# A change to a kernel

A Trainium2 kernel in raw Bass. Each change is traced through the code before it is run; then its result is given, and at the end why.

## The inputs

From the reference program:

~~~python
kernel_name = 'mk_seq_preln_d2_jaxref_r8_545c63'
~~~

The reference program's inputs, by name, type and shape:

~~~text
L0_attn_h_t: float32 [2, 1024, 128]
L0_attn_W_DQ: float32 [128, 32]
L0_attn_b_DQ: float32 [32]
L0_attn_W_UQ: float32 [32, 1024]
L0_attn_b_UQ: float32 [1024]
L0_attn_W_DKV: float32 [128, 32]
L0_attn_b_DKV: float32 [32]
L0_attn_W_UK: float32 [32, 1024]
L0_attn_b_UK: float32 [1024]
L0_attn_W_UV: float32 [32, 1024]
L0_attn_b_UV: float32 [1024]
L0_attn_W_QR: float32 [32, 256]
L0_attn_b_QR: float32 [256]
L0_attn_W_KR: float32 [128, 32]
L0_attn_b_KR: float32 [32]
L0_attn_W_O: float32 [1024, 128]
L0_attn_b_O: float32 [128]
L0_ffn_gate_w: float32 [8, 128]
L0_ffn_expert_gate: float32 [8, 352, 128]
L0_ffn_expert_up: float32 [8, 352, 128]
L0_ffn_expert_down: float32 [8, 128, 352]
L0_ffn_shared_gate: float32 [352, 128]
L0_ffn_shared_up: float32 [352, 128]
L0_ffn_shared_down: float32 [128, 352]
L1_attn_w_qkv: float32 [128, 384]
L1_attn_w_out: float32 [128, 128]
L1_ffn_Wr: float32 [128, 8]
L1_ffn_br: float32 [8]
L1_ffn_W1: float32 [8, 128, 128]
L1_ffn_b1: float32 [8, 128]
L1_ffn_W2: float32 [8, 128, 128]
L1_ffn_b2: float32 [8, 128]
~~~

## The kernel

This version passes the check below. Parts that the changes do not touch are left out, as marked.

~~~python
from contextlib import ExitStack
import numpy as np
import concourse.bass as bass
from concourse import mybir
ALU = mybir.AluOpType
ACT = mybir.ActivationFunctionType
AX_X = mybir.AxisListType.X
F32 = mybir.dt.float32
F32R = mybir.dt.float32r
BF16 = mybir.dt.bfloat16
I32 = mybir.dt.int32
P = 128
D = 128
B, S = 2, 1024
T = B * S
NT = T // P
TS = S // P
CH = 512
NCH = T // CH
TC = CH // P
EPS = 1e-5
H0, DK, DC, DR = 8, 128, 32, 32
NZ = 3 * DC + 2
NZM = NZ + 2
# ... lines 25 to 31 stand in the diff
FM = [128, 128, 96]
WCOLS = 2 * F0 + 3 * D
TOPK = 2
NB = TS * TOPK + E0 - 1
QUAD = 4
NQ = -(-NB // QUAD)
QUADS = [min(QUAD, NB - QUAD * g) for g in range(NQ)]
# ... lines 39 to 43 left out
HG = 4
U1 = B * (H1 // HG)
RS = 32
# ... lines 47 to 50 left out
for c in range(S // CH):
    j0 = c * TC
    ST1 += [(c, ((j, 0, CH),)) for j in range(j0 + 1)]
# ... lines 54 to 62 stand in the diff
        parts = [((i0, 0, P), (i0 + 2, P, 3 * P)), ((i0 + 1, 0, 2 * P),), ((i0 + 3, 0, CH),)]
# ... lines 64 to 80 left out
        self.sem, self.n = sem, 0
# ... lines 82 to 85 left out
def build(nc, d, out):
    with ExitStack() as ctx:
        def sb(name, shape, dt=F32):
            return ctx.enter_context(nc.sbuf_tensor(name, shape, dt))
        def sem(name):
# ... lines 91 to 101 stand in the diff
                  for n in ("to_experts", "of_experts"))
        xnT = sb("xnT", [P, T])
        stats = sb("stats", [P, NT, 6])
        mv = sb("mv", [P, NT, 2])
        lnv = sb("lnv", [P, 5, NT])
        ident = sb("ident", [P, P])
# ... lines 108 to 111 left out
        ones = sb("ones", [P, P])
# ... lines 113 to 117 left out
        e0, e1, e2 = H0 * 65, H0 * (65 + NZ), H0 * (65 + NZ + DC + 1)
        uk = early[:, 0:e0].rearrange("p (h n) -> p h n", h=H0)
        uq = early[:, e0:e1].rearrange("p (h n) -> p h n", h=H0)
        uv = early[:, e1:e2].rearrange("p (h n) -> p h n", h=H0)
# ... lines 122 to 139 stand in the diff
        key_stack1 = [stacks[:, i * HG * S:(i + 1) * HG * S].rearrange("p (r n) -> p r n", r=HG) for i in range(2)]
        query_stack1 = [cq[:, i * S:(i + 1) * S] for i in range(2)]
        cT = sb("cT", [P, 2, CH])
# ... lines 143 to 148 left out
        mx = [sb(f"mx{i}", [P, HG * TS]) for i in range(2)]
        mx_part = [sb(f"mx_part{i}", [P, HG * TS]) for i in range(2)]
        pt = sb("pt", [P, 8, CH])
        rden = sb("rden", [P, HG * TC])
        big = sb("big", [P, 2, TS, B, D])
# ... lines 154 to 175 left out
        qstage = [sb(f"qstage{i}", [P, TS, HG, RS], F32R) for i in range(2)]
# ... lines 177 to 182 stand in the diff
        norm = sb("norm", [P, 4, TC])
# ... lines 184 to 200 left out
        proj_in, zmap_in, vo_in = map(sem, ("proj_in", "zmap_in", "vo_in"))
        consts = sem("consts")
        identr_ok, ones_ok, fixed = sem("identr_ok"), sem("ones_ok"), sem("fixed")
        rows_fixed = sem("rows_fixed")
        ln_stats, ln_aggr, ln_var, ln_root, ln_step, ln_xn, ln_turn, ln_xT = map(
            sem, ("ln_stats", "ln_aggr", "ln_var", "ln_root", "ln_step", "ln_xn", "ln_turn", "ln_xT"))
# ... lines 207 to 219 stand in the diff
        x_load, y_store = ([sem(f"{n}{i}") for i in range(2)] for n in ("x_load", "y_store"))
        x_turn, xs_hi_ok, xs_lo_ok = map(sem, ("x_turn", "xs_hi_ok", "xs_lo_ok"))
        bg_mm, bu_mm, bsilu, bh_done, bh_turn, bh_T, by_mm, by_ok = map(
            sem, ("bg_mm", "bu_mm", "bsilu", "bh_done", "bh_turn", "bh_T", "by_mm", "by_ok"))
# ... lines 224 to 231 left out
        s1_mm, max1_done, m1_split, m1_turn, m1_rows = map(
            sem, ("s1_mm", "max1_done", "m1_split", "m1_turn", "m1_rows"))
        st1_mm, exp1_done, pv1_mm, ctx1_out = map(sem, ("st1_mm", "exp1_done", "pv1_mm", "ctx1_out"))
# ... lines 235 to 243 stand in the diff
        def _(sp):
# ... lines 245 to 266 left out
            for b in range(B):
                rows = xs[b].rearrange("(p r) n -> p (r n)", p=P)
# ... lines 269 to 271 left out
            def load(q):
# ... lines 273 to 277 left out
                rows = xs[b][g * QUAD * P:(g * QUAD + QUADS[g]) * P, :].rearrange("(k p) n -> p k n", p=P)
                sp.dma_start(blocks[:, q % 2, 0:QUADS[g], :], rows).then_inc(x_load[q % 2], 16)
            def store(q):
                b, g = q // NQ, q % NQ
                sp.wait_ge(by_ok, b * NB + g * QUAD + QUADS[g])
                rows = ys[b][g * QUAD * P:(g * QUAD + QUADS[g]) * P, :].rearrange("(k p) n -> p k n", p=P)
# ... lines 284 to 299 left out
        @block.gpsimd
# ... lines 301 to 307 stand in the diff
            nc.gpsimd.memset(mstage[:, :, :, 3 * DC:NZ].bitcast(F32), 1.0).then_inc(rows_fixed, 1)
# ... lines 309 to 358 stand in the diff
                                        ALU.subtract).then_inc(w_lo_ok, 1)
# ... lines 360 to 429 left out
        def _(act):
            def copy(dst, src):
                return nc.scalar.activation(dst, src, ACT.Copy)
# ... lines 433 to 462 left out
            def first_ckv(b):
                act.wait_ge(ckv_mm, b + 1)
                copy(ckv[:, :, b, 0:DC], ps[:, CKV_BANK, b * TS * DC:(b + 1) * TS * DC]
                     .rearrange("p (t n) -> p t n", n=DC)).then_inc(ckv_done, 1)
# ... lines 467 to 495 stand in the diff
                v = ps[:, PREP_BANKS[g], 0:4 * NZ].rearrange("p (h n) -> p h n", n=NZ)
                copy(zmap[0:DC, 4 * g:4 * g + 4, :], v[0:DC]).then_inc(prep_done, 1)
                copy(zmap[64:65, 4 * g:4 * g + 4, :], v[64:65]).then_inc(prep_done, 1)
# ... lines 499 to 520 left out
            first_ckv(1)
# ... lines 522 to 547 stand in the diff
            def gate_exps(b):
                act.wait_ge(gate_sub, b + 1)
                nc.scalar.activation(g8[:, 1, b * TS:(b + 1) * TS], g8[:, 0, b * TS:(b + 1) * TS], ACT.Exp).then_inc(gate_exp, 1)
            def shared_silu(c):
                for f in range(3):
                    n, m = 3 * c + f, FM[f]
                    act.wait_ge(eg_mm, n + 1)
# ... lines 555 to 573 stand in the diff
            shared_silu(0)
# ... lines 575 to 584 left out
            def front_qkv(c, t):
                i, b, bank = c % 2 * TC + t, c // 2, ps[:, FRONT_BANK, :]
# ... lines 587 to 624 left out
            def stack(u, pp, n):
                act.wait_ge(stack_turn, u * 4 + (n + 1))
                cols = slice(n // 2 * CH, (n // 2 + 1) * CH)
# ... lines 628 to 710 left out
        def _(pe):
            mm = nc.tensor.matmul
# ... lines 713 to 737 left out
            def first_z(k):
                h, c = k % HP, k // HP
# ... lines 740 to 844 stand in the diff
                ins = mm(ps[0:65, PREP_BANKS[g], r * NZ:(r + 1) * NZ], uk[:, h, :], uq[:, h, :], start=True, stop=True)
                if r == 3:
                    ins.then_inc(prep_mm, 1)
# ... lines 848 to 853 left out
            pe.wait_ge(prep_done, 4)
            pe.wait_ge(rows_fixed, N_ROWS_FIRST)
# ... lines 856 to 863 stand in the diff
                    first_z(2)
# ... lines 865 to 887 left out
                if n == 23:
                    make_z(1, 0, None)
                if n == 26:
# ... lines 891 to 939 stand in the diff
                    ins = nc.tensor.transpose(ps[:, XNT1_BANKS[c], t * P:(t + 1) * P], xn[:, c * TC + t, :], ident[:])
                ins.then_inc(ln_turn, 1)
# ... lines 942 to 978 left out
            pe.wait_ge(wm_in, 16)
# ... lines 980 to 986 stand in the diff
            pe.wait_ge(o_add, NCH)
# ... lines 988 to 1157 left out
                def piece(k, n):
                    if s and n < MX1_STEP[k]:
                        scores_max1(u + 1, 1 - pp, MX1_UPTO[k] - MX1_STEP[k] + n, False)
# ... lines 1161 to 1272 left out
        def _(dve):
# ... lines 1274 to 1304 left out
            def layer_norm(k, ready):
# ... lines 1306 to 1322 left out
                v.tensor_scalar(lnv[:, 3, :], lnv[:, 1, :], -0.5, 1.5, ALU.mult, ALU.add).then_inc(ln_step, 1)
                dve.wait_ge(ln_step, s + 4)
                v.tensor_tensor(lnv[:, 4, :], lnv[:, 2, :], lnv[:, 3, :], ALU.mult).then_inc(ln_step, 1)
# ... lines 1326 to 1332 stand in the diff
                cols, bank = slice(c * CH, (c + 1) * CH), CQ_BANKS[c]
                dve.wait_ge(cq_hi, c + 1)
                v.scalar_tensor_tensor(out=cq[DC:2 * DC, cols], in0=ps[DC:2 * DC, bank, :], scalar=bdq[DC:2 * DC, 0:1],
                                       in1=cq[DC:2 * DC, cols].bitcast(F32), op0=ALU.add,
                                       op1=ALU.subtract).then_inc(cq_lo, 1)
            def z_lo_part(u, pp, k):
                h, c = k % HP, k // HP
# ... lines 1340 to 1411 stand in the diff
            half_rstd(0, 0)
# ... lines 1413 to 1418 left out
            half_stats(0, 3)
# ... lines 1420 to 1427 stand in the diff
                    half_rstd(0, 1)
                if n == 8:
                    z_lo_part(0, 0, 2)
                if n == 10:
                    z_lo_part(0, 0, 3)
                if n == 15:
# ... lines 1434 to 1457 stand in the diff
                half_stats(1, c)
# ... lines 1459 to 1499 left out
            def slots(b):
                ts, o = slice(b * TS, (b + 1) * TS), 2 * P * b + TS * E0
                before = ps[:, ROUTE_BANK, o:o + TS * E0].rearrange("p (t e) -> p t e", e=E0)
                total = ps[:, ROUTE_BANK, o + TS * E0:o + TS * E0 + E0]
                used, start, end = (counts[:, j, :] for j in range(3))
# ... lines 1505 to 1805 left out
    uv, uvb = heads(a["L0_attn_W_UV"], a["L0_attn_b_UV"], DK)
# ... lines 1807 to 1856 left out
~~~

## The check

Each version is built for the chip and then run in the instruction-level simulator with its race detector on. The run must end, and the outputs must be finite and agree with the reference within bounds. A version can fail by a data race, a semaphore race, a deadlock, NaN or inf, wrong values, a read of memory that it has not written, or a refusal by the build. The simulator fills memory that was never written with NaN and refuses most reads of bytes that still belong to an earlier tile. The race detector takes semaphore waits and drains, with what follows from them, as order. Queue order serves between TensorE's matmuls and transposes, except in the row-tile case below; on another engine it does not order a compute instruction's write after an earlier compute instruction's read, whatever the distance. It also counts as data races, when nothing orders them, two engines on one PSUM bank and 32-partition quadrant, reads included; two matmuls from different row tiles of one tiling mode into one bank and quadrant; and two Pool instructions in which different Q7 cores both read or both write the same 16 partitions, the cores being counted from each operand's start partition. A wait on an engine's compute instruction covers its earlier compute instructions. Most reads of SBUF or PSUM bytes last written under another tensor's name are refused, padding included.

## Change 1, to the kernel above

~~~diff
--- before.py
+++ after.py
@@ -25,7 +25,9 @@
 HP = 2
 U0 = B * H0 // HP
 UH = H0 // HP
-K0 = (S // CH) * TS
+QH = S // CH
+HQ = HP * QH
+NPAIR = TS // 2
 SCALE0 = 1.0 / float(DK + DR) ** 0.5
 E0, F0 = 8, 352
 NE = E0 + 1
@@ -54,9 +56,27 @@
     ST1 += [(c, ((j0 + 1, 0, CH - P), (j0 + 3, CH - P, P))), (c, ((j0 + 2, 0, CH - 2 * P),))]
 K1 = len(ST1)
 K1_FIRST = [c for c, _ in ST1].index(1)
-MX0 = [(h, j, c) for c in range(S // CH) for j in range(TS) for h in range(HP)]
-MX0_STEP = 3
-Z0_SECOND, CTX0_BEFORE, CTX0_FIRST, TURN0_MAX, Z0_FIRST = (0, 1), 2, 10, (11, 11, 12, 13), (14, 15)
+MX0_FIRST = [(h, j, c) for c in range(QH) for j in range(TS) for h in range(HP)]
+MX0 = [(h, j, c) for c in range(QH) for h in range(HP) for j in range(TS)]
+NMX0 = len(MX0)
+def max_slots(u):
+    here = [(0, 4), (1, 2), (2, 5), (3, 5), (4, 4)] if u else [(0, 5), (1, 4), (2, 5), (3, 5), (4, 4)]
+    slots = [[] for _ in range(TS)]
+    n = NMX0 - sum(w for _, w in here)
+    for k, w in here:
+        for i in range(w):
+            slots[k].append((u + 1, n))
+            n += 1
+    assert n == NMX0
+    for k in range(5, TS):
+        slots[k] = [(u + 2, 4 * (k - 5) + i) for i in range(4)]
+    if u:
+        slots[1] = [None, None] + slots[1]
+    return [[p if p and p[0] < U0 else None for p in row] + [None] * (5 - len(row)) for row in slots]
+MAX0_AHEAD = 9
+Z0_AT = {0: (1, 2), 1: (1, 3), 3: (2, 0), 4: (2, 1)}
+TURN0_AT = {(5, 1): 0, (6, 0): 1, (6, 1): 2, (7, 0): 3}
+DEN0_AT = {3: 0, 5: 1, 7: 2}
 MX1 = []
 for i0, c in ((0, 0), (TC, 0), (TC, 1)):
     if c * TC == i0:
@@ -91,11 +111,11 @@
             return ctx.enter_context(nc.semaphore(name))
         ps = ctx.enter_context(nc.psum_tensor("ps", [P, 8, CH], F32))
         ps_wide, ps_pair, ps_ctx, ps_misc = ps[:, 0:4, :], ps[:, 4:6, :], ps[:, 6, :], ps[:, 7, :]
-        MAX0_BANKS, TURN0_BANKS, ST0_BANKS, CTX_BANK = (0, 1, 7), (2, 3), (4, 5), 6
+        MAX0_BANKS, TURN0_BANK, DEN_BANK, ST0_BANKS, CTX_BANK = (0, 1, 7), 2, 3, (4, 5), 6
         MAX1_BANKS, ST1_BANKS, TURN1_BANK = (0, 1), (2, 3, 4, 5), 7
         MAX0_BANKS_FIRST, MAX1_BANKS_FIRST = (4, 5, 7), MAX1_BANKS + ST1_BANKS
-        PREP_BANKS, VO_BANK, CKV_BANK = (0, 1), 7, 1
-        XNT_BANKS, CQ_BANKS, KV_BANKS, TURN0_BANKS_FIRST = (4, 5, 0, 0), (6, 0, 6, 6), (7, 1, 2, 3), (4, 5, 0, 1)
+        PREP_BANKS, VO_BANK, VO_BIAS_BANK, CKV_BANK, Z0_BANKS_FIRST = (0, 1), 6, 3, 1, (2, 3)
+        XNT_BANKS, CQ_BANKS, KV_BANKS, TURN0_BANKS_FIRST = (4, 5, 0, 0), (6, 0, 6, 6), (7, 1, 2, 3), (4, 5, 2, 3)
         x = sb("x", [P, NT, D])
         xn = sb("xn", [P, NT, D])
         xs, ys = ([nc.dram_tensor(f"{n}{b}", (NB * P, D), F32, kind="Internal").ap() for b in range(B)]
@@ -122,18 +142,16 @@
         wo = early[:, e2:].rearrange("p (h n) -> p h n", h=H0)
         v1 = early[:, 0:TS * B * H1 * (DH + 1)].rearrange("p (t b h w) -> p t b h w", t=TS, b=B, h=H1)
         zmap = sb("zmap", [65, H0, NZ])
-        zcur = sb("zcur", [65, HP, NZ])
         bo = sb("bo", [1, D])
-        vo = sb("vo", [P, 2, D])
-        vo_bias = sb("vo_bias", [1, D])
+        vo = sb("vo", [P, QH, 2, D])
+        vo_bias = sb("vo_bias", [P, D])
         a0, a1 = 4 * HP * S, 4 * HP * S + T
         rounded = sb("rounded", [P, a1 + HP * TS * NZM], F32R)
         cq = rounded[:, a0:a1]
         half = sb("half", [P, T])
         kvr = half[0:65, :]
         ao = half[:].rearrange("p (t b n) -> p t b n", t=TS, b=B)
-        ckv = sb("ckv", [P, TS, B, DC + 1])
-        ckv_cur = [sb(f"ckv_cur{i}", [P, TS, DC + 1]) for i in range(2)]
+        ckv = sb("ckv", [P, TS, B, DC])
         stacks = rounded[:, 0:a0]
         key_stack, query_stack = ([stacks[:, (2 * k + i) * HP * S:(2 * k + i + 1) * HP * S]
                                    .rearrange("p (h n) -> p h n", h=HP) for i in range(2)] for k in range(2))
@@ -177,6 +195,9 @@
         blocks = kstage[1][:].bitcast(F32).rearrange("p t h w -> p (t h w)").rearrange("p (q k n) -> p q k n", q=2, k=QUAD)
         spare = qstage[1][:].rearrange("p t h w -> p (t h w)")
         xs_hi, xs_lo = [x_hi, spare[:, 0:CH]], [x_lo[:], spare[:, CH:2 * CH]]
+        pair_sum = [[t.rearrange("p (i n) -> p i n", i=HQ)[:, i, :] for i in range(HQ)]
+                    for t in (xn[:].rearrange("p t n -> p (t n)"), xnT[:])]
+        ctxT = big[:].rearrange("p a t b n -> p (a t b n)").rearrange("p (b g c n) -> p b g c n", b=B, g=2, c=QH)
         rawqk = xn[:, TC:TC + 4, :].rearrange("p a n -> p (a n)").rearrange("p (k t n) -> p k t n", k=2, t=TS)
         zero = sb("zero", [P, 1])
         gelu_first = sb("gelu_first", [1, 1])
@@ -207,13 +228,13 @@
         prep_mm, prep_done = sem("prep_mm"), sem("prep_done")
         cq_mm, cq_hi, cq_lo, kv_mm, kv_done, ckv_mm, ckv_done = map(
             sem, ("cq_mm", "cq_hi", "cq_lo", "kv_mm", "kv_done", "ckv_mm", "ckv_done"))
-        zcur_ok, cq_copied, ckv_copied, ctx_T = map(sem, ("zcur_ok", "cq_copied", "ckv_copied", "ctx_T"))
-        ctx_turn, v_copied, ctx1_T, ctx1_turn = map(sem, ("ctx_turn", "v_copied", "ctx1_T", "ctx1_turn"))
+        cq_copied, ctx_T, pair_add, den_mm, bias_add = map(sem, ("cq_copied", "ctx_T", "pair_add", "den_mm", "bias_add"))
+        v_copied, ctx1_T, ctx1_turn = map(sem, ("v_copied", "ctx1_T", "ctx1_turn"))
         v_ones = sem("v_ones")
         z_mm, z_hi, z_lo, mx_ok, mx1_ok = map(sem, ("z_mm", "z_hi", "z_lo", "mx_ok", "mx1_ok"))
         s_mm, max_done, m_split, m_turn, m_rows = map(sem, ("s_mm", "max_done", "m_split", "m_turn", "m_rows"))
         st_mm, exp_done, pv_mm, ctx_out = map(sem, ("st_mm", "exp_done", "pv_mm", "ctx_out"))
-        o_turn, o_T, o_mm, o_add = map(sem, ("o_turn", "o_T", "o_mm", "o_add"))
+        o_mm, o_add = map(sem, ("o_mm", "o_add"))
         gate_mm, gate_step, gate_exp, gate_sub = map(sem, ("gate_mm", "gate_step", "gate_exp", "gate_sub"))
         chosen_in, count_mm, slot_ok, block_ok = map(sem, ("chosen_in", "count_mm", "slot_ok", "block_ok"))
         xs_zero, scattered = sem("xs_zero"), [sem(f"scattered{b}") for b in range(B)]
@@ -235,9 +256,21 @@
         o1_turn, o1_T, o1_mm, o1_add = map(sem, ("o1_turn", "o1_T", "o1_mm", "o1_add"))
         rt_mm, rt_step, idx_ok, chosen_ok, b2_ok = map(sem, ("rt_mm", "rt_step", "idx_ok", "chosen_ok", "b2_ok"))
         f_mm, gelu_done, y_mm, y_add = map(sem, ("f_mm", "gelu_done", "y_mm", "y_add"))
-        N_CONST = 4
+        N_CONST = 3
+        def z_bank(u, k):
+            return Z0_BANKS_FIRST[k % 2] if u == 0 or (u == 1 and k < 2) else TURN0_BANK
+        def max_bank(u, n):
+            return MAX0_BANKS_FIRST[n % 3] if u == 0 else MAX0_BANKS[((u - 1) * NMX0 + n) % 3]
+        def turn_bank(u, k):
+            return TURN0_BANKS_FIRST[k] if u == 0 else TURN0_BANK
+        def pt0(k, i):
+            return pt[:, HQ * (k % 2) + i, :]
+        def ctx_rows(pp, i):
+            h, c = i // QH, i % QH
+            g = HP * ((c + pp) % 2) + h
+            return slice(DC * g, DC * (g + 1))
         XT_BANK, FRONT_BANK, ROUTE_BANK, XNT1_BANKS = 7, 6, 6, (6, 7, 7, 4)
-        N_FIXED, N_ROWS_FIRST, N_ROWS = 2, 4, 6
+        N_FIXED, N_ROWS_FIRST, N_ROWS = 1, 4, 5
         PROJ_LOADS, ZMAP_LOADS, VO_LOADS, W0_LOADS, W1_LOADS = 5, 3, 3, 7, 8
         block = ctx.enter_context(nc.Block())
         @block.sync
@@ -301,7 +334,7 @@
         def _(pool):
             nc.gpsimd.memset(kvr[64:65, :], 1.0).then_inc(rows_fixed, 1)
             pool.wait_ge(rows_fixed, 1)
-            nc.gpsimd.memset(query_stack[0][96:NZ].bitcast(F32), 1.0).then_inc(rows_fixed, 1)
+            nc.gpsimd.memset(cq[96:NZ].bitcast(F32), 1.0).then_inc(rows_fixed, 1)
             pool.wait_ge(rows_fixed, 2)
             nc.gpsimd.memset(mstage[:, :, :, 0:3 * DC].bitcast(F32), 0.0).then_inc(rows_fixed, 1)
             pool.wait_ge(rows_fixed, 3)
@@ -309,50 +342,50 @@
             pool.wait_ge(rows_fixed, 4)
             nc.gpsimd.memset(key_stack[1][96:NZM].bitcast(F32), 1.0).then_inc(rows_fixed, 1)
             pool.wait_ge(rows_fixed, 5)
-            nc.gpsimd.memset(query_stack[1][96:NZ].bitcast(F32), 1.0).then_inc(rows_fixed, 1)
-            def first_copy_cq(pp, hf):
-                src = cq[0:3 * DC, hf * CH:(hf + 1) * CH]
-                nc.gpsimd.tensor_copy(query_stack[pp][0:3 * DC, :, hf * CH:(hf + 1) * CH],
+            def copy_cq(pp, b, hf):
+                cols = slice(hf * CH, (hf + 1) * CH)
+                src = cq[0:3 * DC, b * S + hf * CH:b * S + (hf + 1) * CH]
+                nc.gpsimd.tensor_copy(query_stack[pp][0:3 * DC, :, cols],
                                       src.unsqueeze(1).broadcast_to([3 * DC, HP, CH])).then_inc(cq_copied, 1)
             def second_norm_chunk(c):
                 for t in range(c * TC, (c + 1) * TC):
                     nc.gpsimd.tensor_scalar(xn[:, t, :], x[:, t, :], mv[:, t, 0:1], lnv[:, 4, t:t + 1],
                                             ALU.subtract, ALU.mult).then_inc(ln_xn, 1)
             pool.wait_ge(cq_lo, 1)
-            first_copy_cq(0, 0)
-            pool.wait_ge(prep_done, 4)
-            pool.wait_ge(zmap_in, 16 * ZMAP_LOADS)
-            for h in range(HP):
-                nc.gpsimd.tensor_copy(zcur[:, h, :], zmap[:, HP + h, :]).then_inc(zcur_ok, 1)
+            copy_cq(0, 0, 0)
             pool.wait_ge(cq_lo, 2)
-            first_copy_cq(0, 1)
+            copy_cq(0, 0, 1)
             pool.wait_ge(ln_step, 10)
             for c in range(2, NCH):
                 second_norm_chunk(c)
-            first_copy_cq(1, 0)
             nc.gpsimd.memset(zero[:], 0.0).then_inc(consts, 1)
-            nc.gpsimd.memset(ckv[:, :, :, DC:DC + 1], 1.0).then_inc(consts, 1)
             nc.gpsimd.memset(kstage[0][:].bitcast(F32), 0.0).then_inc(consts, 1)
             nc.gpsimd.memset(qstage[0][:].bitcast(F32), 0.0).then_inc(consts, 1)
-            def unit0(u, pp, wait):
-                if wait:
-                    pool.wait_ge(z_mm, u * 4)
-                    for h in range(HP):
-                        nc.gpsimd.tensor_copy(zcur[:, h, :], zmap[:, bass.ds((u % UH) * HP + h, 1), :]
-                                              .rearrange("p o n -> p (o n)")).then_inc(zcur_ok, 1)
-                    pool.wait_ge(pv_mm, u * K0 - K0)
-                nc.gpsimd.tensor_copy(ckv_cur[pp][:], ckv[:].rearrange("p t b n -> p t (b n)")
-                                      [:, :, bass.ds((u // UH) * (DC + 1), DC + 1)]).then_inc(ckv_copied, 1)
-            pool.wait_ge(ckv_done, 1)
-            pool.wait_ge(consts, N_CONST)
-            for u in range(2):
-                unit0(u, u, False)
-            pool.wait_ge(ckv_done, 2)
-            with pool.Fori(1, U0 // 2) as i:
-                for pp in range(2):
-                    unit0(i * 2 + pp, pp, True)
+            for hf in range(QH):
+                copy_cq(1, 0, hf)
+            def pair_adds(u, j):
+                G = u * NPAIR + j
+                for i in range(HQ):
+                    pool.wait_ge(exp_done, (u * TS + 2 * j + 1) * HQ + i + 1)
+                    if i == 0 and G >= 2:
+                        pool.wait_ge(den_mm, G - 1)
+                    nc.gpsimd.tensor_tensor(pair_sum[j % 2][i], pt0(0, i), pt0(1, i), ALU.add).then_inc(pair_add, 1)
+            pool.wait_ge(prep_done, 6)
+            pool.wait_ge(ln_xn, NT)
+            pool.wait_ge(ln_turn, NCH)
+            for u in range(U0):
+                for j in range(NPAIR):
+                    pair_adds(u, j)
+                    if u == 0:
+                        xc = x[:, j * TC:(j + 1) * TC, :]
+                        nc.gpsimd.tensor_tensor(xc, xc, vo_bias[:].unsqueeze(1).broadcast_to([P, TC, D]),
+                                                ALU.add).then_inc(bias_add, 1)
+                    if u in (UH - 1, UH) and j < QH:
+                        if j == 0:
+                            pool.wait_ge(st_mm, (u - 1) * TS * HQ)
+                        copy_cq(u % 2, 1, j)
             pool.wait_ge(wm_in, 16)
-            pool.wait_ge(pv_mm, U0 * K0)
+            pool.wait_ge(pv_mm, U0 * TS)
             for e in range(E0):
                 pool.wait_ge(w_hi_ok, e + 1)
                 nc.gpsimd.tensor_tensor(w_lo[:, e, :], wm[:, e, 0:2 * F0], w_hi[:, e, :].bitcast(F32),
@@ -467,29 +500,30 @@
             def z_hi_copy(u, pp, k):
                 h, c = k % HP, k // HP
                 act.wait_ge(z_mm, u * 4 + (k + 1))
-                copy(key_stack[pp][0:NZ, h, c * CH:(c + 1) * CH], ps[0:NZ, TURN0_BANKS[k % 2], :]).then_inc(z_hi, 1)
-            def exps0(u, t, first):
-                for h in range(HP):
-                    act.wait_ge(st_mm, u * (HP * K0) + (HP * t + h + 1))
-                    if not (first and t < 4):
-                        act.wait_ge(pv_mm, u * K0 + (t - 3))
-                    nc.scalar.activation(pt[:, (HP * t + h) % 8, :], ps[:, ST0_BANKS[h], :], ACT.Exp,
-                                         scale=SCALE0).then_inc(exp_done, 1)
-            def context_T(u, c, first):
-                act.wait_ge(pv_mm, u * K0 + (c + 1) * TS)
-                if not first:
-                    act.wait_ge(ctx_turn, u * 2 + (c - 1))
-                copy(cT[:, c, :], ps[:, CTX_BANK, :]).then_inc(ctx_T, 1)
-            def unit0(u, pp, first=False, s=True, z=True):
-                for t in range(K0):
-                    exps0(u, t, first)
-                    if s and t in Z0_SECOND:
-                        z_hi_copy(u + 1, 1 - pp, 2 + Z0_SECOND.index(t))
-                    if t == TS:
-                        context_T(u, 0, first)
-                    if z and t in Z0_FIRST:
-                        z_hi_copy(u + 2, pp, Z0_FIRST.index(t))
-                context_T(u, 1, first)
+                copy(key_stack[pp][0:NZ, h, c * CH:(c + 1) * CH], ps[0:NZ, z_bank(u, k), :]).then_inc(z_hi, 1)
+            def exp0(u, pp, k, i):
+                G = u * TS + k
+                act.wait_ge(st_mm, G * HQ + i + 1)
+                if G >= 2 and i == 0:
+                    act.wait_ge(pv_mm, G - 1)
+                if G >= 2 and k % 2 == 0:
+                    act.wait_ge(pair_add, (G // 2 - 1) * HQ + i + 1)
+                nc.scalar.activation(pt0(k, i), ps[:, ST0_BANKS[i % 2], :], ACT.Exp, scale=SCALE0).then_inc(exp_done, 1)
+            def context_T(u):
+                act.wait_ge(pv_mm, (u + 1) * TS)
+                if u:
+                    act.wait_ge(ctx_out, 3 * u)
+                copy(cT[:, 1, :], ps[:, CTX_BANK, :]).then_inc(ctx_T, 1)
+            def unit0(u, pp):
+                for k in range(TS):
+                    for i in range(HQ):
+                        exp0(u, pp, k, i)
+                        if u and k == 0 and i == 1:
+                            context_T(u - 1)
+                    if k in Z0_AT:
+                        du, n = Z0_AT[k]
+                        if u + du < U0:
+                            z_hi_copy(u + du, (u + du) % 2, n)
             half_ln_act(0, 0)
             for g in range(2):
                 act.wait_ge(prep_mm, g + 1)
@@ -522,26 +556,18 @@
             act.wait_ge(rows_fixed, N_ROWS)
             for k in range(2):
                 z_hi_copy(1, 1, k)
-            unit0(0, 0, first=True)
-            unit0(1, 1)
-            with act.Fori(1, U0 // 2 - 1) as i:
-                unit0(i * 2, 0)
-                unit0(i * 2 + 1, 1)
-            unit0(U0 - 2, 0, z=False)
-            unit0(U0 - 1, 1, s=False, z=False)
+            act.wait_ge(prep_mm, 3)
+            copy(vo[:], ps[:, VO_BANK, :].rearrange("p (c g n) -> p c g n", c=QH, g=2)).then_inc(prep_done, 1)
             act.wait_ge(prep_mm, 4)
-            copy(vo[:], ps[:, VO_BANK, 0:2 * D].rearrange("p (g n) -> p g n", g=2)).then_inc(prep_done, 1)
-            copy(vo_bias[:], ps[0:1, VO_BANK, 2 * D:3 * D]).then_inc(prep_done, 1)
+            copy(vo_bias[:], ps[:, VO_BIAS_BANK, 0:D]).then_inc(prep_done, 1)
+            for u in range(U0):
+                unit0(u, u % 2)
+            context_T(U0 - 1)
             def hi_weights(e):
                 if e == 0:
                     act.wait_ge(wm_in, 16)
-                    act.wait_ge(pv_mm, U0 * K0)
+                    act.wait_ge(pv_mm, U0 * TS)
                 copy(w_hi[:, e, :], wm[:, e, 0:2 * F0]).then_inc(w_hi_ok, 1)
-            def output_T(c):
-                act.wait_ge(o_turn, 2 * c + 2)
-                if c >= 2:
-                    act.wait_ge(o_mm, c - 1)
-                copy(pt[:, 4 * (c % 2):4 * (c % 2) + 2, :], ps_wide[:, 2 * (c % 2):2 * (c % 2) + 2, :]).then_inc(o_T, 1)
             def second_xnT(c):
                 act.wait_ge(ln_turn, NCH + c + 1)
                 copy(xnT[:, c * CH:(c + 1) * CH], ps[:, XNT1_BANKS[c], :]).then_inc(ln_xT, 1)
@@ -555,19 +581,11 @@
                     if n >= 2:
                         act.wait_ge(h_done, n - 1)
                     nc.scalar.activation(pt[0:m, 6 + n % 2, :], ps[0:m, n % 2, :], ACT.Silu).then_inc(silu_done, 1)
-            output_T(0)
-            hi_weights(0)
-            hi_weights(1)
-            output_T(1)
-            hi_weights(2)
-            hi_weights(3)
-            output_T(2)
+            for e in range(3):
+                hi_weights(e)
             half_ln_act(1, 0)
-            hi_weights(4)
-            hi_weights(5)
-            output_T(3)
-            hi_weights(6)
-            hi_weights(7)
+            for e in range(3, E0):
+                hi_weights(e)
             second_xnT(0)
             second_xnT(1)
             gate_exps(0)
@@ -740,105 +758,102 @@
                 pe.wait_ge(kv_done, c + 1)
                 if k >= 2:
                     pe.wait_ge(z_lo, k - 1)
-                mm(ps[0:NZ, TURN0_BANKS[k % 2], :], zmap[:, h, :], kvr[:, c * CH:(c + 1) * CH],
+                mm(ps[0:NZ, z_bank(0, k), :], zmap[:, h, :], kvr[:, c * CH:(c + 1) * CH],
                    start=True, stop=True).then_inc(z_mm, 1)
             def value_maps():
+                for c in range(QH):
+                    for h in range(H0):
+                        g, r = h // 4, (h + 2 * c) % 4
+                        ins = mm(ps[DC * r:DC * (r + 1), VO_BANK, (2 * c + g) * D:(2 * c + g + 1) * D], uv[:, h, 0:DC], wo[:, h, :],
+                                 start=True, stop=True)
+                ins.then_inc(prep_mm, 1)
+            def value_bias():
+                o = ps[:, VO_BIAS_BANK, 0:D]
                 for h in range(H0):
-                    g, r = h // 4, h % 4
-                    ins = mm(ps[32 * r:32 * r + 32, VO_BANK, g * D:(g + 1) * D], uv[:, h, 0:DC], wo[:, h, :],
-                             start=True, stop=True)
-                ins.then_inc(prep_mm, 1)
-                for h in range(H0):
-                    mm(ps[0:1, VO_BANK, 2 * D:3 * D], uv[:, h, DC:DC + 1], wo[:, h, :], start=(h == 0), stop=False)
-                mm(ps[0:1, VO_BANK, 2 * D:3 * D], ones[0:1, 0:1], bo[:], start=False, stop=True).then_inc(prep_mm, 1)
+                    mm(o, uv[:, h, DC:DC + 1].broadcast_to([P, P]), wo[:, h, :], start=(h == 0), stop=False)
+                mm(o, ones[0:1, :], bo[:], start=False, stop=True).then_inc(prep_mm, 1)
             def make_z(u, k, before):
                 h, c = k % HP, k // HP
-                if k == 0:
-                    pe.wait_ge(zcur_ok, u * HP)
+                b, h0 = u // UH, u % UH * HP
                 if before:
-                    pe.wait_ge(*before)
-                mm(ps[0:NZ, TURN0_BANKS[k % 2], :], zcur[:, h, :], kvr[:, bass.ds((u // UH) * S + c * CH, CH)],
+                    pe.wait_ge(z_lo, before)
+                mm(ps[0:NZ, z_bank(u, k), :], zmap[:, h0 + h, :], kvr[:, b * S + c * CH:b * S + (c + 1) * CH],
                    start=True, stop=True).then_inc(z_mm, 1)
-            def scores_max(u, pp, s, first):
-                h, j, c = MX0[s]
-                if s == 0:
-                    pe.wait_ge(z_lo, u * 4 + 2)
-                    pe.wait_ge(cq_copied, u * 2 + 1)
-                if s == HP * TC:
-                    pe.wait_ge(cq_copied, u * 2 + 2)
-                if s == HP * TS:
-                    pe.wait_ge(z_lo, u * 4 + 4)
-                banks = MAX0_BANKS_FIRST if first else MAX0_BANKS
-                if s >= len(banks):
-                    pe.wait_ge(max_done, u * len(MX0) + (s + 1 - len(banks)))
-                elif not first:
-                    pe.wait_ge(max_done, u * len(MX0))
-                mm(ps[:, banks[s % len(banks)], :], query_stack[pp][0:NZ, h, j * P:(j + 1) * P],
-                   key_stack[pp][0:NZ, h, c * CH:(c + 1) * CH], start=True, stop=True).then_inc(s_mm, 1)
-            def turn_max(u, k, before, first=False):
+            def scores_max(u, n):
+                h, j, c = (MX0_FIRST if u == 0 else MX0)[n]
+                b, N = u // UH, u * NMX0 + n
+                pe.wait_ge(z_lo, 4 * u + (HP * c + h + 1 if u else HP * (c + 1)))
+                if c == 0 and (u == 0 and h == 0 or u == UH) and j % TC == 0:
+                    pe.wait_ge(cq_lo, QH * b + j // TC + 1)
+                if N >= 3:
+                    pe.wait_ge(max_done, N - 2)
+                mm(ps[:, max_bank(u, n), :], cq[0:NZ, b * S + j * P:b * S + (j + 1) * P],
+                   key_stack[u % 2][0:NZ, h, c * CH:(c + 1) * CH], start=True, stop=True).then_inc(s_mm, 1)
+            def turn_max(u, k):
                 h, hf = k // 2, k % 2
                 if k == 0:
                     pe.wait_ge(m_split, u * 2 + 2)
-                if before:
-                    pe.wait_ge(*before)
-                bank = TURN0_BANKS_FIRST[k] if first else TURN0_BANKS[hf]
+                    pe.wait_ge(z_lo, min(4 * (u + 1) + 2, 4 * U0))
+                elif u:
+                    pe.wait_ge(m_rows, u * 4 + k)
                 for t in range(TC):
-                    ins = nc.tensor.transpose(ps[0:NZM, bank, t * P:(t + 1) * P].bitcast(F32R),
+                    ins = nc.tensor.transpose(ps[0:NZM, turn_bank(u, k), t * P:(t + 1) * P].bitcast(F32R),
                                               mstage[:, h, hf * TC + t, :], identr[:])
                 ins.then_inc(m_turn, 1)
-            def scores(u, pp, h, t, first):
-                c, kt = t // TS, t % TS
-                if t == 0 and h == 0:
+            def scores(u, pp, k, i):
+                h, c = i // QH, i % QH
+                n = (u * TS + k) * HQ + i
+                if k == 0 and i == 0:
                     pe.wait_ge(m_rows, u * 4 + 4)
-                if not (first and t == 0):
-                    pe.wait_ge(exp_done, u * (HP * K0) + (HP * (t - 1) + h + 1))
-                mm(ps[:, ST0_BANKS[h], :], key_stack[pp][0:NZM, h, kt * P:(kt + 1) * P],
+                    pe.wait_ge(cq_copied, QH * (2 * (u // UH) + min(u % UH, 1) + 1))
+                if n >= 2:
+                    pe.wait_ge(exp_done, n - 1)
+                mm(ps[:, ST0_BANKS[i % 2], :], key_stack[pp][0:NZM, h, k * P:(k + 1) * P],
                    query_stack[pp][0:NZM, h, c * CH:(c + 1) * CH], start=True, stop=True).then_inc(st_mm, 1)
-            def values(u, pp, t, first):
-                c, kt = t // TS, t % TS
-                if t == 0:
-                    pe.wait_ge(ckv_copied, u + 1)
-                if kt == 0 and not (first and c == 0):
-                    pe.wait_ge(ctx_T, u * 2 + c)
-                pe.wait_ge(exp_done, u * (HP * K0) + (HP * t + HP))
-                for h in range(HP):
-                    ins = mm(ps[64 * h:64 * h + DC + 1, CTX_BANK, :], ckv_cur[pp][:, kt, :],
-                             pt[:, (HP * t + h) % 8, :], start=(kt == 0), stop=(kt == TS - 1))
+            def values(u, pp, k):
+                if k == 0 and u:
+                    pe.wait_ge(ctx_T, u)
+                pe.wait_ge(exp_done, (u * TS + k + 1) * HQ)
+                for i in range(HQ):
+                    ins = mm(ps[ctx_rows(pp, i), CTX_BANK, :], ckv[:, k, u // UH, :], pt0(k, i), start=(k == 0), stop=(k == TS - 1))
                 ins.then_inc(pv_mm, 1)
-            def turn_context(u, c, before):
-                pe.wait_ge(ctx_T, u * 2 + (c + 1))
-                if before:
-                    pe.wait_ge(*before)
-                for t in range(TC):
-                    ins = nc.tensor.transpose(ps[:, TURN0_BANKS[1 - c], t * P:(t + 1) * P],
-                                              cT[:, c, t * P:(t + 1) * P], ident[:])
-                ins.then_inc(ctx_turn, 1)
-            def unit0(u, pp, first=False, s=True, z=True):
-                def piece(t, n):
-                    if s and MX0_STEP * t + n < len(MX0):
-                        scores_max(u + 1, 1 - pp, MX0_STEP * t + n, False)
-                for t in range(K0):
-                    for h in range(HP):
-                        scores(u, pp, h, t, first)
-                        piece(t, h)
-                    if t:
-                        values(u, pp, t - 1, first)
-                    piece(t, 2)
-                    if s and t in Z0_SECOND:
-                        k = 2 + Z0_SECOND.index(t)
-                        make_z(u + 1, k, (z_lo, u * 4 + (k + 3)))
-                    if t == CTX0_BEFORE and not first:
-                        turn_context(u - 1, 1, (z_lo, u * 4 + 7) if s else None)
-                    if t == CTX0_FIRST:
-                        turn_context(u, 0, (z_lo, u * 4 + 8) if s else None)
-                    for k in range(4):
-                        if s and t == TURN0_MAX[k]:
-                            turn_max(u + 1, k, (m_rows, u * 4 + (k + 3)) if k >= 2 else (ctx_out, u * 4 + 2) if k
-                                     else None if first else (ctx_out, u * 4))
-                    if z and t in Z0_FIRST:
-                        k = Z0_FIRST.index(t)
-                        make_z(u + 2, k, (m_rows, u * 4 + (k + 7)))
-                values(u, pp, K0 - 1, first)
+            def denominators(u, pp, j):
+                if j == 0 and u:
+                    pe.wait_ge(ctx_out, 3 * (u - 1) + 1)
+                pe.wait_ge(pair_add, (u * NPAIR + j + 1) * HQ)
+                for i in range(HQ):
+                    ins = mm(ps[ctx_rows(pp, i), DEN_BANK, :], ones[:, 0:DC], pair_sum[j % 2][i], start=(j == 0), stop=(j == NPAIR - 1))
+                ins.then_inc(den_mm, 1)
+            def unit0(u, pp):
+                slots = max_slots(u)
+                def piece(k, n):
+                    if slots[k][n]:
+                        scores_max(*slots[k][n])
+                def turn(k, end):
+                    if u + 1 < U0 and (k, end) in TURN0_AT:
+                        turn_max(u + 1, TURN0_AT[k, end])
+                for k in range(TS):
+                    for i in range(2):
+                        scores(u, pp, k, i)
+                        piece(k, i)
+                    if k:
+                        values(u, pp, k - 1)
+                    elif u:
+                        values(u - 1, 1 - pp, TS - 1)
+                    if k == 1 and u:
+                        denominators(u - 1, 1 - pp, NPAIR - 1)
+                    if k in DEN0_AT:
+                        denominators(u, pp, DEN0_AT[k])
+                    turn(k, 0)
+                    for i in range(2, HQ):
+                        scores(u, pp, k, i)
+                        piece(k, i)
+                    piece(k, 4)
+                    if k in Z0_AT:
+                        du, n = Z0_AT[k]
+                        if u + du < U0:
+                            make_z(u + du, n, None if n == 2 else 4 * (u + du) + n)
+                    turn(k, 1)
             pe.wait_ge(zmap_in, 16 * ZMAP_LOADS)
             for h in range(H0):
                 g, r = h // 4, h % 4
@@ -856,8 +871,8 @@
             first_z(0)
             first_z(1)
             first_cq(1)
-            for n in range(len(MX0)):
-                scores_max(0, 0, n, True)
+            for n in range(NMX0):
+                scores_max(0, n)
                 if n == 2:
                     first_kv(1)
                 if n == 4:
@@ -891,49 +906,41 @@
                     make_z(1, 1, None)
             pe.wait_ge(identr_ok, 1)
             pe.wait_ge(ckv_done, B)
+            pe.wait_ge(cq_lo, NCH)
+            pe.wait_ge(consts, N_CONST)
+            for n in range(3):
+                scores_max(1, n)
+            pe.wait_ge(vo_in, 16 * VO_LOADS)
+            pe.wait_ge(ones_ok, 1)
+            pe.wait_ge(z_lo, 6)
+            value_maps()
+            value_bias()
+            for n in range(3, 6):
+                scores_max(1, n)
             for k in range(4):
-                turn_max(0, k, None, first=True)
-            pe.wait_ge(consts, N_CONST)
+                if k == 3:
+                    pe.wait_ge(prep_done, 6)
+                turn_max(0, k)
+            for n in range(6, MAX0_AHEAD):
+                scores_max(1, n)
             pe.wait_ge(rows_fixed, N_ROWS)
-            unit0(0, 0, first=True)
-            unit0(1, 1)
-            with pe.Fori(1, U0 // 2 - 1) as i:
-                unit0(i * 2, 0)
-                unit0(i * 2 + 1, 1)
-            unit0(U0 - 2, 0, z=False)
-            unit0(U0 - 1, 1, s=False, z=False)
-            pe.wait_ge(vo_in, 16 * VO_LOADS)
-            value_maps()
-            turn_context(U0 - 1, 1, (ctx_out, 4 * U0 - 2))
-            ctxn = big[:].rearrange("p a t b n -> p (a t b n)").rearrange("p (t b n) -> p t b n", t=TS, b=B)
-            def o_turns(c):
-                if c == 0:
-                    pe.wait_ge(ctx_out, 4 * U0)
-                if c >= 2:
-                    pe.wait_ge(o_T, c - 1)
-                for g in range(2):
-                    for t in range(TC):
-                        b, i = (c * TC + t) // TS, (c * TC + t) % TS
-                        ins = nc.tensor.transpose(ps_wide[:, 2 * (c % 2) + g, t * P:(t + 1) * P],
-                                                  ctxn[:, i, b, g * P:(g + 1) * P], ident[:])
-                    ins.then_inc(o_turn, 1)
+            for u in range(U0):
+                unit0(u, u % 2)
+            values(U0 - 1, 1, TS - 1)
             def o_mms(c):
-                pe.wait_ge(o_T, c + 1)
-                if c == 0:
-                    pe.wait_ge(prep_done, 6)
+                b, cc = c // QH, c % QH
+                pe.wait_ge(ctx_out, 3 * UH * (b + 1))
                 if c >= 2:
                     pe.wait_ge(o_add, c - 1)
                 for t in range(TC):
                     o = ps_pair[:, c % 2, t * P:(t + 1) * P]
                     for g in range(2):
-                        mm(o, pt[:, 4 * (c % 2) + g, t * P:(t + 1) * P], vo[:, g, :], start=(g == 0), stop=False)
-                    ins = mm(o, ones[0:1, :], vo_bias[:], start=False, stop=True)
+                        ins = mm(o, ctxT[:, b, g, cc, t * P:(t + 1) * P], vo[:, cc, g, :], start=(g == 0), stop=(g == 1))
                 ins.then_inc(o_mm, 1)
-            for c in range(NCH + 1):
-                if c < NCH:
-                    o_turns(c)
-                if c:
-                    o_mms(c - 1)
+            o_mms(0)
+            denominators(U0 - 1, 1, NPAIR - 1)
+            for c in range(1, NCH):
+                o_mms(c)
             def second_turns(c):
                 pe.wait_ge(ln_xn, NT + (c + 1) * TC)
                 for t in range(TC):
@@ -980,7 +987,6 @@
             second_turns(0)
             second_turns(1)
             gate_logits(0)
-            pe.wait_ge(o_T, NCH)
             shared_up(0)
             expert_counts(0)
             second_turns(2)
@@ -1326,7 +1332,6 @@
                 dve.wait_ge(ln_step, s + 5)
                 for c in LAST_NORM_ORDER[0:3] if k == 2 else range(NCH):
                     norm_chunk(c)
-            v.memset(ps[:, CTX_BANK, :], 0.0).then_inc(fixed, 1)
             v.memset(ones[:], 1.0).then_inc(ones_ok, 1)
             v.memset(key_stack[0][96:NZM].bitcast(F32), 1.0).then_inc(fixed, 1)
             def first_cq_lo(c):
@@ -1340,72 +1345,76 @@
                 cols = slice(c * CH, (c + 1) * CH)
                 dve.wait_ge(z_hi, u * 4 + (k + 1))
                 rows = slice(2 * DC, 3 * DC + 1)
-                v.tensor_tensor(key_stack[pp][rows, h, cols], ps[rows, TURN0_BANKS[k % 2], :],
+                v.tensor_tensor(key_stack[pp][rows, h, cols], ps[rows, z_bank(u, k), :],
                                 key_stack[pp][rows, h, cols].bitcast(F32), ALU.subtract).then_inc(z_lo, 1)
-            def copy_cq(u, pp, hf, wait):
-                if wait:
-                    dve.wait_ge(st_mm, u * (HP * K0) + (HP * TS * (hf + 1) - 2 * HP * K0))
-                src = cq[0:3 * DC, bass.ds((u // UH) * S + hf * CH, CH)]
-                v.tensor_copy(query_stack[pp][0:3 * DC, :, hf * CH:(hf + 1) * CH],
-                              src.unsqueeze(1).broadcast_to([3 * DC, HP, CH])).then_inc(cq_copied, 1)
-            def maximum(u, pp, s, first=False):
-                h, j, c = MX0[s]
-                banks = MAX0_BANKS_FIRST if first else MAX0_BANKS
-                dve.wait_ge(s_mm, u * len(MX0) + (s + 1))
-                v.tensor_reduce(mx_part[pp][:, s:s + 1], ps[:, banks[s % len(banks)], :], AX_X, ALU.max).then_inc(max_done, 1)
-            def split_max(u, pp, first):
-                dve.wait_ge(max_done, u * len(MX0) + len(MX0))
-                n = HP * TS
+            def maximum(u, n):
+                h, j, c = (MX0_FIRST if u == 0 else MX0)[n]
+                o = (c * HP + h) * TS + j
+                dve.wait_ge(s_mm, u * NMX0 + n + 1)
+                v.tensor_reduce(mx_part[u % 2][:, o:o + 1], ps[:, max_bank(u, n), :], AX_X, ALU.max).then_inc(max_done, 1)
+            def split_max(u):
+                pp, n = u % 2, HP * TS
+                dve.wait_ge(max_done, (u + 1) * NMX0)
                 v.tensor_tensor(mx[pp][:, 0:n], mx_part[pp][:, 0:n], mx_part[pp][:, n:2 * n],
                                 ALU.max).then_inc(mx_ok, 1)
                 dve.wait_ge(mx_ok, u + 1)
-                m = mx[pp][:, 0:n].rearrange("p (t h) -> p h t", h=HP)
-                if not first:
+                m = mx[pp][:, 0:n].rearrange("p (h t) -> p h t", h=HP)
+                if u:
                     dve.wait_ge(m_turn, u * 4)
                 v.tensor_scalar(mstage[:, :, :, NZ], m, -1.0, None, ALU.mult).then_inc(m_split, 1)
                 dve.wait_ge(m_split, u * 2 + 1)
                 v.scalar_tensor_tensor(out=mstage[:, :, :, NZ + 1], in0=m, scalar=-1.0,
                                        in1=mstage[:, :, :, NZ].bitcast(F32), op0=ALU.mult,
                                        op1=ALU.subtract).then_inc(m_split, 1)
-            def max_rows(u, pp, h, hf, first=False):
-                bank = TURN0_BANKS_FIRST[2 * h + hf] if first else TURN0_BANKS[hf]
-                dve.wait_ge(m_turn, u * 4 + (2 * h + hf + 1))
-                v.tensor_copy(query_stack[pp][96:NZM, h, hf * CH:(hf + 1) * CH],
-                              ps[96:NZM, bank, :]).then_inc(m_rows, 1)
-            ctxn = big[:].rearrange("p a t b n -> p (a t b n)").rearrange("p (t n) -> p t n", t=TS)
-            def contexts_out(u, c, first=False):
-                dve.wait_ge(ctx_turn, u * 2 + (c + 1))
-                a = ps[:, TURN0_BANKS[1 - c], :].rearrange("p (t h n) -> p t h n", t=TC, h=HP)
-                r = rden[:, 0:TC * HP].rearrange("p (t h) -> p t h", h=HP)
-                if not first:
-                    dve.wait_ge(ctx_out, u * 4 + 2 * c)
-                v.reciprocal(r, a[:, :, :, DC]).then_inc(ctx_out, 1)
-                dve.wait_ge(ctx_out, u * 4 + (2 * c + 1))
-                dst = ctxn[:, c * TC:(c + 1) * TC, bass.ds(u * (HP * DC), HP * DC)].rearrange("p t (h n) -> p t h n", h=HP)
-                v.tensor_tensor(dst, a[:, :, :, 0:DC], r.unsqueeze(3).broadcast_to([P, TC, HP, DC]),
-                                ALU.mult).then_inc(ctx_out, 1)
-            def unit0(u, pp, first=False, s=True, z=True):
-                for n in range(len(MX0)):
-                    if s and n == 1:
-                        copy_cq(u + 1, 1 - pp, 1, not first)
-                    for k in range(2):
-                        if s and n == MX0_STEP * (Z0_SECOND[k] + 1):
-                            z_lo_part(u + 1, 1 - pp, 2 + k)
-                    if n == MX0_STEP * (CTX0_BEFORE + 1) and not first:
-                        contexts_out(u - 1, 1)
-                    if s:
-                        maximum(u + 1, 1 - pp, n)
-                if s:
-                    split_max(u + 1, 1 - pp, False)
-                contexts_out(u, 0, first)
-                if s:
-                    for h in range(HP):
-                        for hf in range(2):
-                            max_rows(u + 1, 1 - pp, h, hf)
-                if z:
-                    copy_cq(u + 2, pp, 0, True)
-                    for k in range(2):
-                        z_lo_part(u + 2, pp, k)
+            def max_rows(u, k):
+                if u >= U0:
+                    return
+                h, hf = k // 2, k % 2
+                dve.wait_ge(m_turn, u * 4 + k + 1)
+                v.tensor_copy(query_stack[u % 2][96:NZM, h, hf * CH:(hf + 1) * CH],
+                              ps[96:NZM, turn_bank(u, k), :]).then_inc(m_rows, 1)
+            def contexts_out(u):
+                pp, b, g = u % 2, u // UH, u % UH // 2
+                dve.wait_ge(den_mm, (u + 1) * NPAIR)
+                v.reciprocal(cT[:, 0, :], ps[:, DEN_BANK, :]).then_inc(ctx_out, 1)
+                dve.wait_ge(ctx_out, 3 * u + 1)
+                dve.wait_ge(ctx_T, u + 1)
+                for c in range(QH):
+                    r0 = 2 * DC * ((c + pp) % 2)
+                    rows = slice(r0, r0 + 2 * DC)
+                    v.tensor_tensor(ctxT[rows, b, g, c, :], cT[rows, 1, :], cT[rows, 0, :], ALU.mult).then_inc(ctx_out, 1)
+            def unit0(u):
+                slots = max_slots(u)
+                def pieces(k, *ns):
+                    for n in ns:
+                        if slots[k][n]:
+                            maximum(*slots[k][n])
+                def z_lo_at(k):
+                    du, n = Z0_AT[k]
+                    if u + du < U0:
+                        z_lo_part(u + du, (u + du) % 2, n)
+                pieces(0, 0, 1, 2, 3, 4)
+                z_lo_at(0)
+                pieces(1, 0, 1, 2, 3, 4)
+                if u:
+                    contexts_out(u - 1)
+                z_lo_at(1)
+                pieces(2, 0, 1, 2, 3, 4)
+                pieces(3, 0, 1, 2, 3, 4)
+                z_lo_at(3)
+                pieces(4, 0, 1, 2, 3, 4)
+                if u + 1 < U0:
+                    split_max(u + 1)
+                z_lo_at(4)
+                pieces(5, 0, 1, 2, 3, 4)
+                max_rows(u + 1, 0)
+                pieces(6, 0, 1)
+                max_rows(u + 1, 1)
+                pieces(6, 2, 3, 4)
+                max_rows(u + 1, 2)
+                pieces(7, 0, 1)
+                max_rows(u + 1, 3)
+                pieces(7, 2, 3, 4)
             for c in range(2):
                 half_stats(0, c)
             half_var(0, 0)
@@ -1420,8 +1429,8 @@
             half_var(0, 1)
             z_lo_part(0, 0, 0)
             z_lo_part(0, 0, 1)
-            for n in range(len(MX0)):
-                maximum(0, 0, n, True)
+            for n in range(NMX0):
+                maximum(0, n)
                 if n == 1:
                     first_cq_lo(1)
                 if n == 3:
@@ -1434,24 +1443,24 @@
                     first_cq_lo(2)
                 if n == 19:
                     first_cq_lo(3)
-            split_max(0, 0, True)
-            for h in range(HP):
-                for hf in range(2):
-                    max_rows(0, 0, h, hf, first=True)
-            dve.wait_ge(cq_lo, NCH)
-            dve.wait_ge(cq_copied, 3)
-            for k in range(2):
-                z_lo_part(1, 1, k)
-            unit0(0, 0, first=True)
-            unit0(1, 1)
-            with dve.Fori(1, U0 // 2 - 1) as i:
-                unit0(i * 2, 0)
-                unit0(i * 2 + 1, 1)
-            unit0(U0 - 2, 0, z=False)
-            unit0(U0 - 1, 1, s=False, z=False)
-            contexts_out(U0 - 1, 1)
+                if n == 27:
+                    z_lo_part(1, 1, 0)
+                if n == 30:
+                    z_lo_part(1, 1, 1)
+            split_max(0)
+            for n in range(6):
+                maximum(1, n)
+            for k in range(4):
+                max_rows(0, k)
+            for n in range(6, MAX0_AHEAD):
+                maximum(1, n)
+            for u in range(U0):
+                unit0(u)
+            contexts_out(U0 - 1)
             def add_output1(c):
                 dve.wait_ge(o_mm, c + 1)
+                if c == 0:
+                    dve.wait_ge(bias_add, NCH)
                 xc = x[:, c * TC:(c + 1) * TC, :].rearrange("p t n -> p (t n)")
                 v.tensor_tensor(xc, ps_pair[:, c % 2, :], xc, ALU.add).then_inc(o_add, 1)
                 dve.wait_ge(o_add, c + 1)
~~~

### Trace

1. The hunks in order.
- Constants: `QH=2`, `HQ=4`, `NPAIR=4`, two MAX0 orders, `max_slots`, `Z0_AT`, `TURN0_AT`, `DEN0_AT`.
- Banks: TURN0 becomes bank 2, DEN bank 3, VO bank 6, VO_BIAS bank 3, first Z banks (2,3).
- Buffers: `zcur` and `ckv_cur` go, `vo` becomes [P,2,2,D], `vo_bias` becomes [P,D], `ckv` loses its ones column, and `pair_sum` (over xn, xnT) and `ctxT` (over big) are new views.
- Semaphores: `pair_add`, `den_mm` and `bias_add` arrive. `N_CONST` 4→3, `N_FIXED` 2→1, `N_ROWS` 6→5.
- Pool: ones rows go into `cq`, `copy_cq` moves here, pair sums and the bias add are new.
- Act, PE, DVE: unit 0 is unrolled, denominators come from a ones matmul, and the context stays transposed.

2. Counts of the slots. For u=0, `here` sums to 5+4+5+5+4=23, and n starts at 32-23=9, which equals `MAX0_AHEAD`. Slots 5..7 carry (u+2, 0..11), so 12 are ahead. For u≥1, `here` sums to 4+2+5+5+4=20, starting at 12. Slot 1 becomes two None plus two entries. Every unit's 32 scores appear once, and PE and DVE share the table. In row 0 for u=1 the width is 4, and the padding covers index 4. These counts close.

3. Max banks. Does N-2 release the right bank? Unit 0 uses (4,5,7) by n%3; unit 1 uses (0,1,7) by n%3. At u=1, n=0 has N=32 and waits for max_done 30. Bank 0 was last used by earlier kv, ckv and xnT work, with `ckv_done` B waited before and the cq_lo wait on 4. Bank 7 was last used by unit 0 at n=29 (29%3=2), the 30th reduce. Unit 1 n=2 has N=34 and waits 32. Within later units (32(u-1)+n)%3 is continuous, so N-3 held the bank and the wait N-2 covers it. Closed.

4. DVE order against PE order in the start-up. PE: max(1,0..2), value_maps, max(1,3..5), turns of unit 0, max(1,6..8). DVE: split_max(0), max(1,0..5), max_rows(0,0..3), max(1,6..8). PE waits `z_lo` 6 before value_maps; DVE supplies z_lo(1,1,0) at n==27 and (1,1,1) at n==30, giving 4+2=6. ACT's z_hi_copy(1,1,k) precedes them and needs z_mm 5 and 6. make_z(1,0) is at n==23 on PE and make_z(1,1) after n==26. At n=27 DVE waits z_hi for 5, and ACT waits `rows_fixed` N_ROWS=5 first, from Pool's fifth memset. Pool gives 1 (kvr), 2 (cq), 3, 4 (mstage), 5 (key_stack[1]). Closed.

5. Ones rows in cq. `cq[96:NZ]` is rows 96..97, read by scores_max through `cq[0:NZ]`. PE's prep wait is `rows_fixed` N_ROWS_FIRST=4, later than 2. first_cq_lo and cq copies write rows below 96 as far as printed. cq comes later as `query_stack1` with another layout, under the same tensor `rounded`. Rows 96..99 of `query_stack` come from max_rows: mstage columns 96..97 are ones, transposed, so the query rows are all written. Closed.

6. Query stack reuse. copy_cq runs for (0,b=0) twice, (1,b=0) twice, then at u=3 (`UH-1`) for stack 1 and at u=4 for stack 0, both b=1. But unit 4 is the first with b=1 and has pp=0; unit 5 has pp=1. At u=UH-1=3, `copy_cq(u % 2=1, ...)` overwrites stack 1, which unit 3 (b=0, pp=1) is to read. The loop then waits `st_mm, (u-1)*TS*HQ` = 2·32=64, meaning units 0 and 1 are finished. Would that overwrite unit 3's queries with batch 1?

7. The number of units decides this. `U0 = B*H0//HP` = 2·8//2 = 8 and `UH = H0//HP` = 4. Units 0..3 are batch 0, units 4..7 batch 1. Unit 3's `scores` waits cq_copied ≥ QH·(0+min(3,1)+1)=4; unit 4 waits 2·(2+0+1)=6; unit 5 waits 8. Thus copies 5 and 6 must serve unit 4 in stack 0, and 7 and 8 unit 5 in stack 1. The code writes stack u%2 with u=3 → stack 1, u=4 → stack 0. That reads as inverted unless the `copy_cq` call runs after pairs of the same unit.8. Following it with numbers. At u=3, Pool's pair_adds(3,0) waits exp_done up to (24+1)·4+4=104, so unit 3's key tiles 0 and 1 have been scored and exponentiated. Then `st_mm ≥ 64` passes, and `copy_cq(1, 1, 0)` writes `query_stack[1][0:96, :, 0:512]` from `cq` columns 1024..1535, batch 1. PE's `scores(3, 1, k, i)` reads `query_stack[1][0:NZM, h, c*CH:...]` for all k up to 7; `unit0(u, u % 2)` gives pp=1. Tile k=2's i=0 is n=104 and waits only exp_done 103. No printed wait ties it to Pool's copy, before or after. ACT's `pair_add` wait at k=2 asks for (26//2-1)·4+1=49, the pairs of unit 2's last adds plus one of unit 3's first pair, all issued before the copy. So reads for k=2 and the write overlap with nothing between them. That is two engines on the same SBUF bytes.

9. Testing whether `pair_add` indexing could close it. pair_add totals: unit 3 pair 0 covers 49..52. The ACT wait at k=2 reaches 52 for i=3, and Pool's copy comes after increment 52. PE's h=0, c=0 score at k=2 (i=0) needs no Pool progress beyond 48. The suspicion stands. The `st_mm` wait of 64 is weaker than what pair_adds already implies.

10. The data too. Later tiles k≥4 of unit 3 follow pair_add of pair 1, after copy j=0, so they use batch 1's queries. Unit 4 waits cq_copied 6, met by the u=3 copies, and reads stack 0, still batch 0; its own copies into stack 0 come during unit 4, again beside its reads. Values would be wrong as well.

11. Remaining places, briefly.
- Pair sums: pair_adds waits den_mm G-1 before reusing slot j%2. Pool has waited ln_xn NT and ln_turn NCH, so xn is free; xnT's earlier reads precede scores on PE's queue.
- DEN bank 3: den(u,0) waits ctx_out 3(u-1)+1, the reciprocal of u-1. The context bank's ctx_T wait is u.
- Row tiles: context and denominator matmuls use K=128, so only column tiles differ, by quadrant.
- `contexts_out`: ctx_out counts 3 per unit; o_mms waits 12 and 24, as required. cT slot 1 waits 3u.
- The DVE reciprocal writes cT slot 0 after its earlier reads by the same engine. Before that, `dve.wait_ge(den_mm, ...)` for unit u follows ctx_out of u-1 through den(u,0)'s PE wait, which asks only for the reciprocal 3(u-1)+1. However den(u,1..3) and later exps follow ctx_T(u-1) and further DVE max reductions with semaphores, so the earlier read is ordered by PE's max_done waits.
- `VO_BIAS_BANK` 3 sits under `turn_bank(0,3)`, guarded by prep_done 6.

12. Weighing. The query copy at u=3 targets the stack that unit 3 is reading, on every schedule, and its overlap with the k=2 reads is unordered. The wrong values follow it, but the race detector would report first. A cycle is not in sight: cq_copied reaches 8 in time for unit 5. The forecast is a data race between Pool's `copy_cq` and PE's `scores`.

Verdict before the run: it fails with a data race (chance of passing: 4 in 100).

### Result

The version failed with a data race.

~~~text
RaceCondition: Single-core race (core 0)
WRITE(rounded) without proper synchronization with prior op READ(rounded) which is PE instruction #556, but this WRITE is only synchronized with PE instructions through #553.
Prior Instruction I-4068 :  PE Matmult wait:S[exp_done]>=103 out=[dt.float32@ps_set+2048:[[4096, 128], [1, 512]]] in=[dt.float32r@rounded_set+6144:[[11840, 100], [1, 512]], dt.float32r@rounded_set+2304:[[11840, 100], [1, 128]]] start_tensor_calc=True stop_tensor_calc=True tile_size=(128, 128) tile_position=(0, 0)  update:S[st_mm]++1
Current Instruction I-297 :  PL TensorCopy wait:S[st_mm]>=64 out=[dt.float32r@rounded_set+6144:[[11840, 96], [1024, 2], [1, 512]]] in=[dt.float32r@rounded_set+9216:[[11840, 96], [0, 2], [1, 512]]]  update:S[cq_copied]++1
~~~

## Trying a fix

Steps 6 to 8: Pool's TensorCopy waits `st_mm` 64 while PE #556 (`exp_done` 103) reads unit 3's stack 1. The copies must target `(u + 1) % 2` after `u * TS * HQ` scores. `contexts_out` likewise lacks a wait before overwriting `cT[:, 0, :]` in unit 7.

~~~diff
--- before.py
+++ after.py
@@ -383,6 +383,6 @@
                     if u in (UH - 1, UH) and j < QH:
                         if j == 0:
-                            pool.wait_ge(st_mm, (u - 1) * TS * HQ)
-                        copy_cq(u % 2, 1, j)
+                            pool.wait_ge(st_mm, u * TS * HQ)
+                        copy_cq((u + 1) % 2, 1, j)
             pool.wait_ge(wm_in, 16)
             pool.wait_ge(pv_mm, U0 * TS)
@@ -1377,4 +1377,6 @@
                 pp, b, g = u % 2, u // UH, u % UH // 2
                 dve.wait_ge(den_mm, (u + 1) * NPAIR)
+                if u:
+                    dve.wait_ge(ctx_out, 3 * u)
                 v.reciprocal(cT[:, 0, :], ps[:, DEN_BANK, :]).then_inc(ctx_out, 1)
                 dve.wait_ge(ctx_out, 3 * u + 1)
~~~

Stack 0 is filled after 96 scores, stack 1 after 128, and units 4 and 5 still wait for 6 and 8 copies. Both score waits are already met by the preceding pair sums, so no cycle arises. Unit 7 has no later maxima to order its reciprocal after unit 6's products, which `ctx_out` 21 now does without changing a count. An unrelated hidden fault, perhaps in left-out lines, is the remaining risk. Chance of passing: 80 in 100.

The patched version passed the check.

The pass confirms both hunks together: the refill now goes to the stack that the next unit uses, behind the last score that reads that stack's old queries. It cures the fault and keeps Pool's copies beside running scores. The `ctx_out` hunk was not run alone; by the code it adds the missing order in unit 7, and for units 1 to 6 it repeats order that later maxima already give. The patched version was not run on a chip.

## Why change 1 failed

The deciding rule comes from the check and the code: a compute instruction's write must be ordered, by waits or explicit drains and what follows from them, after the last read of those bytes. At u=3 the change refilled the stack that unit 3 was still reading, behind a wait that covered only the scores of units 0 and 1. Before the change, `copy_cq(u + 2, pp, 0, True)` refilled the same parity behind a `st_mm` wait on unit u's last reads of that half. The rule also covers a DVE write after DVE's own read.

A chip is harmed too: engines are independent, so unit 3 can take batch 1's queries while unit 4 starts on batch 0's.

The trace in hindsight. Steps 6 to 8 decided it, and step 8 found the pair that the check reported.

Step 11 is false in one claim: "the earlier read is ordered by PE's max_done waits". Unit 7 has no maxima after `contexts_out(6)`, and `denominators(7, 1, 0)` waits only for `ctx_out` 19, the reciprocal, while the multiplies that read slot 0 raise the count to 20 and 21. The next reciprocal's write is therefore unordered by the printed code. No run showed that race; the patched version closes it with `dve.wait_ge(ctx_out, 3 * u)`.

Step 10 is partly false: "Later tiles k≥4 of unit 3 follow pair_add of pair 1". At k=4, i=0 and i=1 wait for `exp_done` 111 and 112, both of k=3. The order is forced from i=2, which waits for 113. Copy j=0 fills only the c=0 columns, so it changes no c=1 score. The wrong values that the step predicts were not shown by a run.

Step 3 is false in a detail: "Bank 0 was last used by earlier kv, ckv and xnT work". By `KV_BANKS` and `CKV_BANK`, kv and ckv do not use bank 0; `PREP_BANKS`, `XNT_BANKS` and `CQ_BANKS` put prep, xnT and cq work there.

To carry over. When a change moves the refill of a double-buffered operand to another engine, work out for each refill which unit reads that slot now and which reads it next, and compare the wait's count with the last read. Check the last trip separately where ordering leans on work that the last unit no longer issues.
